# A change to a kernel

A Trainium2 kernel in raw Bass. Each change is traced through the code before it is run; then its result is given, and at the end why.

## The inputs

From the reference program:

~~~python
kernel_name = 'mk_decoder_preln_d1_seqx_r4_f8b758'
~~~

The reference program's inputs, by name, type and shape:

~~~text
x: float32 [16, 128, 256]
ctx_512: float32 [16, 128, 128]
L0_attn_w_qkv: float32 [3072, 256]
L0_attn_w_proj: float32 [256, 1024]
L0_attn_b_proj: float32 [256]
L0_xattn_Wq: float32 [256, 1024]
L0_xattn_Wk: float32 [128, 1024]
L0_xattn_Wv: float32 [128, 1024]
L0_xattn_Wo: float32 [1024, 256]
L0_xattn_bo: float32 [256]
L0_ffn_wi_w: float32 [1024, 256]
L0_ffn_wo_w: float32 [256, 1024]
L0_ffn_lora_As: float32 [8, 16, 256]
L0_ffn_lora_Bs: float32 [8, 1024, 16]
L0_ffn_top_k_indices: int32 [2]
L0_ffn_top_k_values: float32 [2]
~~~

## The kernel

This version passes the check below. Parts that the changes do not touch are left out, as marked.

~~~python
import numpy as np
import concourse.bass as bass
from concourse import mybir
from concourse.alu_op_type import AluOpType as ALU
F32 = mybir.dt.float32
F32R = mybir.dt.float32r
BF16 = mybir.dt.bfloat16
I16 = mybir.dt.int16
I32 = mybir.dt.int32
ACT = mybir.ActivationFunctionType
AX = mybir.AxisListType.X
P = 128
B, NT, D = 16, 128, 256
H, DH = 16, 64
E = H * DH
F = 1024
CTX = 128
RANK = 16
GB = 4
G = B // GB
TOK = GB * NT
KD = D // P
NP = H // 2
NF = F // P
NQ = 4
STEP = 256
QW = E // NQ
# ... lines 28 to 31 left out
def sbuf_map(nc):
    state = {"at": (nc.sbuf_base + 63) // 64 * 64}
    def place(name, shape, dtype, at=None):
        nbytes = int(np.prod(shape[1:])) * mybir.dt.size(dtype)
        nbytes = (nbytes + 31) // 32 * 32
        if at is None:
            at = state["at"]
            state["at"] = at + nbytes
        return nc.alloc_sbuf_tensor_at(name, list(shape), dtype, offset=at), at, at + nbytes
    return place, state
BLOCKS = 3 * NP
LAG = 3
def build(nc, x, ctxT, wqk, wv, wp, b_proj, wB, bo, wiT, wdT, lora_A, lora_AT, lora_BT, top_i, top_v, out):
    place, mem = sbuf_map(nc)
    def sb(name, shape, dtype, at=None):
        return place(name, shape, dtype, at)[0]
    x_sb = sb("x_sb", [P, B, D], F32)
    region_a = mem["at"]
    wqk_hi = sb("wqk_hi", [P, NP, KD, 2, P], F32R)
    wqk_lo, wqk_at, _ = place("wqk_lo", [P, NP, KD, 2, P], F32R)
    wv_hi = sb("wv_hi", [P, NQ, KD, QW], F32R)
    wv_lo, wv_at, _ = place("wv_lo", [P, NQ, KD, QW], F32R)
    region_p = mem["at"]
# ... lines 55 to 66 stand in the diff
    xnT_lo = sb("xnT_lo", [P, KD, TOK], F32R)
    v_sb = sb("v_sb", [P, GB, E], F32)
    q_sb = sb("q_sb", [P, 2, TOK], F32)
    k_sb = sb("k_sb", [P, 2, TOK], F32)
    e_sb = sb("e_sb", [P, 2, 8, NT], F32)
    p_int, p_at, _ = place("p_int", [P, 2, 8, NT], I16)
    s_sgn, s_at, _ = place("s_sgn", [P, 2, TOK], BF16)
    la0_raw, _, nxt = place("la0_raw", [96, D], F32, at=p_at)
    la0, _, nxt = place("la0", [96, D], F32R, at=nxt)
    o_sgn = sb("o_sgn", [P, TOK], BF16)
    aT_sb = sb("aT_sb", [P, 8, NT], F32)
    oT_hi = sb("oT_hi", [P, TOK], F32R)
    oT_lo = sb("oT_lo", [P, TOK], F32R)
    sgn = sb("sgn", [P, 2, TOK], BF16)
    ri = sb("ri", [P, 2, TOK], I16)
    near = sb("near", [P, TOK], F32)
    si = sb("si", [P, 2, TOK], I16)
    oi = sb("oi", [P, TOK], I16)
    zi = sb("zi", [P, 2, TOK], I16)
    ident = sb("ident", [P, P], F32)
    ident_b = sb("ident_b", [P, P], BF16)
    bias_a = sb("bias_a", [P, D], F32)
    bn_st = sb("bn_st", [P, GB, 6], F32)
    mv = sb("mv", [P, GB, 2], F32)
    veps = sb("veps", [P, GB], F32)
    rstd = sb("rstd", [P, GB], F32)
    mhalf = sb("mhalf", [P, GB], F32)
    sums = sb("sums", [P, 8], F32)
    rsum = sb("rsum", [P, 2, 8], F32)
    rsc = sb("rsc", [P, 2, 8], F32)
    neg_max = sb("neg_max", [P, 8], F32)
    bias_b = sb("bias_b", [P, D], F32)
# ... lines 99 to 111 stand in the diff
    wd_hi, wd_lo, wd_raw = (w[:, 2:4, :].rearrange("p a (f d) -> p (a f) d", d=D) for w in (cw_hi, cw_lo, cw_raw))
    lb1T, _, nxt = place("lb1T", [96, F], F32R, at=region_p)
    lb2T, _, nxt = place("lb2T", [96, F], F32R, at=nxt)
    laT_hi, _, nxt = place("laT_hi", [P, KD, P], F32R, at=nxt)
    laT_lo, _, nxt = place("laT_lo", [P, KD, P], F32R, at=nxt)
    lb_raw, _, nxt = place("lb_raw", [96, F], F32, at=nxt)
    la_raw, _, nxt = place("la_raw", [P, KD, 2 * RANK], F32, at=nxt)
# ... lines 119 to 129 stand in the diff
    y_ps = banks[0:2]
    proj_ps = banks[2:4]
    s_ps = banks[4:6]
    t_ps = banks[6]
    o_ps = banks[7]
    one_ps, v_ps = banks[2], banks[3]
    pT_ps = (banks[3], banks[6])
    low_ps = banks[2]
    up_ps = banks[4:8]
    last_ps = banks[0:4]
    def sem(name):
        return nc.alloc_semaphore(name)
    ld_x = [None] + [sem(f"ld_x{g}") for g in range(1, G)]
    ld_x0 = [sem(f"ld_x0_{b}") for b in range(GB)]
    ld_qk = [sem(f"ld_qk{s}") for s in range(NP)]
    ld_v = [sem(f"ld_v{q}") for q in range(NQ)]
    lh_qk = [None] + [sem(f"lh_qk{s}") for s in range(1, NP)]
# ... lines 147 to 158 stand in the diff
    b_z, b_xb, b_x = sem("b_z"), sem("b_xb"), sem("b_x")
    g_la, g_la0, g_lb, cw_done = sem("g_la"), sem("g_la0"), sem("g_lb"), sem("cw_done")
    m_mm, m_sum, m_hi = (sem(n) for n in ("m_mm", "m_sum", "m_hi"))
    c_t, c_thi, c_tlo, c_u, c_u2 = (sem(n) for n in ("c_t", "c_thi", "c_tlo", "c_u", "c_u2"))
    c_g0, c_r1, c_g, c_ghi, c_glo, c_y0, c_dn, c_x = (
        sem(n) for n in ("c_g0", "c_r1", "c_g", "c_ghi", "c_glo", "c_y0", "c_dn", "c_x"))
    c_y, c_xb = sem("c_y"), sem("c_xb")
    g_const, g_rstd = sem("g_const"), sem("g_rstd")
    idb = sem("idb")
    ln_bn, ln_mv, ln_xn, ln_T, ln_hi, ln_lo = (sem(n) for n in ("ln_bn", "ln_mv", "ln_xn", "ln_T", "ln_hi", "ln_lo"))
    g_veps = sem("g_veps")
    a_blk, a_sgn, a_ri, a_fx = sem("a_blk"), sem("a_sgn"), sem("a_ri"), sem("a_fx")
    a_S, a_ssgn, a_si, a_clip, a_e = (sem(n) for n in ("a_S", "a_ssgn", "a_si", "a_clip", "a_e"))
    a_rs, a_rsc, a_p, a_T, a_aT = (sem(n) for n in ("a_rs", "a_rsc", "a_p", "a_T", "a_aT"))
    a_av, a_osgn, a_oi, a_ohi, a_olo, a_pj = (sem(n) for n in ("a_av", "a_osgn", "a_oi", "a_ohi", "a_olo", "a_pj"))
    a_z, a_zn, a_zi, a_zf, a_x = (sem(n) for n in ("a_z", "a_zn", "a_zi", "a_zf", "a_x"))
    g_bias = sem("g_bias")
    def wait(eng, s, value):
        if isinstance(value, int) and value <= 0:
            return
        eng.wait_ge(s, value)
    LOW_ORDER = (("qk", 1), ("qk", 2), ("v", 1), ("qk", 3), ("qk", 4), ("v", 2), ("p", 0), ("qk", 5), ("p", 1),
                 ("qk", 6), ("v", 3), ("p", 2), ("qk", 7), ("p", 3))
    def low_count(kind, i):
        return LOW_ORDER.index((kind, i)) + 1
    def low_part(kind, i):
        if kind == "p":
            return (w[:, 2 * i:2 * i + 2, :].rearrange("p a d -> p (a d)") for w in (wp_raw, wp_hi, wp_lo))
        if kind == "v":
# ... lines 188 to 196 stand in the diff
        @block.sync
        def _(sp):
            def load_x(g):
                sp.dma_start(x_sb[:, g * GB:(g + 1) * GB, :],
                             x[g * GB:(g + 1) * GB].rearrange("b p d -> p b d")).then_inc(ld_x[g], 16)
            for b in range(2):
                sp.dma_start(x_sb[:, b, :], x[b]).then_inc(ld_x0[b], 16)
            sp.dma_start(wqk_raw[:, 0, :, :, :], wqk[:, 0, :, :, :]).then_inc(ld_qk[0], 16)
            sp.wait_ge(ld_qk[0], 16)
            for kind, i in LOW_ORDER:
                if kind == "qk":
                    sp.dma_start(wqk_raw[:, i, :, :, :], wqk[:, i, :, :, :]).then_inc(ld_qk[i], 16)
                elif kind == "v":
                    sp.dma_start(wv_raw[:, i, :, :], wv[:, i, :, :]).then_inc(ld_v[i], 16)
                elif i == 0:
                    sp.dma_start(wp_raw[:, :, :], wp).then_inc(ld_wp, 16)
                if (kind, i) == ("qk", 4):
                    load_x(1)
            sp.dma_start(bias_a[:, :], b_proj.partition_broadcast(P)).then_inc(ld_b, 16)
            for g in range(2, G):
                load_x(g)
            sp.dma_start(bias_b[:, :], bo.partition_broadcast(P)).then_inc(ld_bb, 16)
# ... lines 219 to 249 stand in the diff
                             x_sb[:, 2 * n:2 * n + 2, :]).then_inc(out_done, 16)
            for b in range(0, GB, 2):
                sp.wait_ge(c_xb, b + 1)
                sp.dma_start(out[(G - 1) * GB + b], x_sb[:, (G - 1) * GB + b, :]).then_inc(out_done, 16)
            sp.wait_ge(out_done, 16 * (2 * G - 2 + GB))
        @block.gpsimd
        def _(pool):
            def load_high(kind, i):
                if kind == "v":
                    nc.gpsimd.dma_start(wv_hi[:, i, :, :], wv[:, i, :, :]).then_inc(lh_v[i], 16)
# ... lines 260 to 263 left out
            def minus_high(lo, raw, hi, width):
                for c in range(0, width, STEP):
                    last = nc.gpsimd.tensor_tensor(lo[:, c:c + STEP], raw[:, c:c + STEP], hi[:, c:c + STEP].bitcast(F32),
                                                   ALU.subtract)
                return last
            def make_low(kind, i):
# ... lines 270 to 273 left out
                minus_high(lo, raw, hi, 512).then_inc(w_lo, 1)
# ... lines 275 to 299 left out
            def a_limited(g, j):
# ... lines 301 to 304 left out
                nc.gpsimd.tensor_scalar(near[:, :], raw_b[:, j * TOK:(j + 1) * TOK], 0.5, -0.5, ALU.min,
                                        ALU.max).then_inc(a_zn, 1)
            def a_add_rows(g, j):
# ... lines 308 to 310 left out
                nc.gpsimd.tensor_scalar(raw_b[:, j * TOK:(j + 1) * TOK], zi[:, j, :], LOW, 1.0 / FIX, ALU.max,
# ... lines 312 to 314 left out
                for b in range(2):
                    xx = x_sb[:, bass.ds((g - 1) * GB + 2 * j + b, 1), :].rearrange("p a d -> p (a d)")
                    i = nc.gpsimd.tensor_tensor(xx, xx, raw_b[:, j * TOK + b * D:j * TOK + (b + 1) * D], ALU.add)
                i.then_inc(a_x, 1)
            def a_slot(g, s, first=False, last=False):
# ... lines 320 to 322 left out
                    inv_std(g + 1, scaled=not last)
                if not (first and s == 0):
                    a_weights(NP * g + s - 1, (s - 1) % 2)
                if first and s == 5:
                    pool.wait_ge(ld_b, 16)
                    nc.gpsimd.tensor_scalar(bias_a[:, :], bias_a[:, :], FIX, 0.0, ALU.mult, ALU.add).then_inc(g_bias, 1)
                    pool.wait_ge(g_bias, 1)
                if not first and s == 3:
                    a_limited(g, 0)
                if not first and s == 4:
# ... lines 333 to 344 stand in the diff
            inv_std(0, scaled=True)
            for part in LOW_ORDER[0:6]:
                load_high(*part)
            pool.wait_ge(ln_xn, 1)
            for part in LOW_ORDER[0:3]:
                make_low(*part)
            for part in LOW_ORDER[6:9]:
                load_high(*part)
            pool.wait_ge(a_clip, 2)
            for part in LOW_ORDER[3:5]:
                make_low(*part)
            nc.gpsimd.sem_inc(a_x, 2)
            for s in range(NP):
                a_slot(0, s, first=True)
                if s == 0:
                    for part in LOW_ORDER[9:]:
                        load_high(*part)
                if s < 5:
# ... lines 363 to 369 stand in the diff
                for s in range(NP):
                    a_slot(g, s)
            for s in range(NP):
                a_slot(G - 1, s, last=True)
            a_weights(NP * G - 1, 1)
            def b_weights(n, half):
                wait(pool, b_rs, n + 1)
                wait(pool, b_T, n - 1)
                nc.gpsimd.sem_inc(g_tick, 1)
# ... lines 379 to 381 left out
            def b_add_bias(g, j):
# ... lines 383 to 387 left out
                for b in range(2):
                    xx = x_sb[:, bass.ds(g * GB + 2 * j + b, 1), :].rearrange("p a d -> p (a d)")
                    i = nc.gpsimd.tensor_tensor(xx, xx, bias_b[:, :], ALU.add)
                i.then_inc(b_xb, 1)
            def b_add_rows(g, j):
# ... lines 393 to 395 left out
                for b in range(2):
                    xx = x_sb[:, bass.ds((g - 1) * GB + 2 * j + b, 1), :].rearrange("p a d -> p (a d)")
                    i = nc.gpsimd.tensor_tensor(xx, xx, raw_b[:, j * TOK + b * D:j * TOK + (b + 1) * D], ALU.add)
                i.then_inc(b_x, 1)
            def merged_low(c):
# ... lines 401 to 403 left out
                i = minus_high(lo, raw, hi, TOK)
                if c % 2 == 1:
                    i.then_inc(cw_done, 1)
            def b_slot(g, s, first=False, merging=False):
# ... lines 408 to 417 left out
                if s == 2 and not first and not merging:
                    pool.wait_ge(ld_wd, 16)
                    pool.wait_ge(lh_wd, 16)
                    raw, hi, lo = (w[:, bass.ds(g, 1), :].rearrange("p a f -> p (a f)") for w in (cw_raw, cw_hi, cw_lo))
                    minus_high(lo, raw, hi, F).then_inc(cw_done, 1)
# ... lines 423 to 426 left out
                if merging:
                    if s == 0:
                        pool.wait_ge(ld_lb, 16 * 6)
                        pool.wait_ge(g_lb, 2)
                        nc.gpsimd.tensor_copy(lb1T[:, :], lb_raw[:, :]).then_inc(g_lb, 1)
                    if s == 1:
                        pool.wait_ge(g_lb, 3)
                        pool.wait_ge(b_xb, 4)
                        for c in range(0, F, STEP):
                            i = nc.gpsimd.tensor_tensor(lb1T[64:96, c:c + STEP], lb_raw[64:96, c:c + STEP],
                                                        lb1T[64:96, c:c + STEP].bitcast(F32), ALU.subtract)
# ... lines 438 to 444 left out
            for s in range(NP):
                b_slot(0, s, first=True)
                if s == 0:
                    nc.gpsimd.dma_start(wd_hi[:, :, :], wdT).then_inc(lh_wd, 16)
                if s == 6:
                    pool.wait_ge(ld_la, 32)
                    for j in range(4):
                        i = nc.gpsimd.tensor_copy(laT_hi[:, :, 32 * j:32 * j + 32], la_raw[:, :, :])
                    i.then_inc(g_la, 1)
                    pool.wait_ge(g_la, 1)
                    for j in range(4):
                        i = nc.gpsimd.tensor_tensor(laT_lo[:, :, 32 * j:32 * j + 32], la_raw[:, :, :],
                                                    laT_hi[:, :, 32 * j:32 * j + 32].bitcast(F32), ALU.subtract)
                    i.then_inc(cw_done, 1)
                    pool.wait_ge(ld_la0, 16 * 3)
                    nc.gpsimd.tensor_copy(la0[:, :], la0_raw[:, :]).then_inc(g_la0, 1)
                    pool.wait_ge(g_la0, 2)
                    nc.gpsimd.tensor_tensor(la0[32:64, :], la0_raw[32:64, :], la0[32:64, :].bitcast(F32),
                                            ALU.subtract).then_inc(g_la0, 1)
                    pool.wait_ge(g_la0, 3)
                if s == 3:
                    pool.wait_ge(a_T, NP * G)
                    nc.gpsimd.memset(la0_raw[:, :], 0.0).then_inc(g_la0, 1)
                    nc.gpsimd.memset(lora_sign[:, :], 1.0).then_inc(g_lb, 1)
                    pool.wait_ge(g_lb, 1)
                    for j in range(3):
                        i = nc.gpsimd.memset(lora_sign[32 * j:32 * j + RANK, :], -1.0)
# ... lines 472 to 475 left out
            with pool.Fori(2, G) as g:
# ... lines 477 to 482 left out
            for j in range(2):
                xx = x_sb[:, (G - 1) * GB + 2 * j:(G - 1) * GB + 2 * j + 2, :].rearrange("p a d -> p (a d)")
                nc.gpsimd.tensor_tensor(xx, xx, raw_b[:, j * TOK:(j + 1) * TOK], ALU.add).then_inc(b_x, 1)
# ... lines 486 to 488 left out
        def _(pe):
            def split3(out_, w_pair, m_pair, first, last, **kw):
                (wh, wl), (mh, ml) = w_pair, m_pair
                pe.matmul(out_, wl, mh, start=first, stop=False, **kw)
                pe.matmul(out_, wh, ml, start=False, stop=False, **kw)
                return pe.matmul(out_, wh, mh, start=False, stop=last, **kw)
            pe.wait_ge(g_warm, 1)
            def keep_busy(count):
                for _ in range(count):
# ... lines 498 to 508 left out
            def a_block_free(g, m):
                if m < 2:
                    wait(pe, ln_lo, 2 * g + 1 + m)
                else:
                    wait(pe, a_ri, BLOCKS * g + m - 1)
            def a_block(g, m, weights):
                a_block_free(g, m)
                for kt in range(KD):
                    if m == 0 and kt == 1:
                        wait(pe, ln_lo, 2 * g + 2)
                    last = split3(proj_ps[m % 2][:, :], [w[:, kt, :] for w in weights],
                                  [t[:, kt, :] for t in (xnT_hi, xnT_lo)], kt == 0, kt == KD - 1)
                last.then_inc(a_blk, 1)
            def a_rows(g, s):
                m = 3 * s + 2
                a_block_free(g, m)
                for i in range(2):
                    b = 2 * (s % 2) + i
                    for kt in range(KD):
                        last = split3(proj_ps[m % 2][:, i * QW:(i + 1) * QW],
                                      [t[:, kt, b * P:(b + 1) * P] for t in (xnT_hi, xnT_lo)],
                                      [w[:, s // 2, kt, :] for w in (wv_hi, wv_lo)], i == 0 and kt == 0, kt == KD - 1,
                                      skip_group_check=True)
# ... lines 532 to 549 left out
            def project_out(n, p, ready, done, weights, y_free, batches=range(GB)):
# ... lines 551 to 553 left out
                for b in batches:
                    first = p == 0 and b % 2 == 0
                    last = split3(y_ps[b // 2][:, (b % 2) * D:(b % 2 + 1) * D],
                                  [t[:, b * P:(b + 1) * P] for t in (oT_hi, oT_lo)],
                                  [w[:, p, :] for w in weights], first, p == NP - 1, skip_group_check=True)
# ... lines 559 to 571 left out
            def a_slot(g, s, first=False):
# ... lines 573 to 580 left out
                def project(batches=range(GB)):
                    if not (first and s <= LAG):
# ... lines 583 to 585 left out
                        project_out(n - LAG - 1, p, a_olo, a_pj, (wp_hi, wp_lo), (a_z, 2 * g), batches)
# ... lines 587 to 594 left out
                if lagged:
                    p = (s - LAG) % NP
                    gg = g if s >= LAG else g - 1
                    a_attend(n - LAG, p, BLOCKS * gg + 6 * (p // 2) + 6)
                if s == NP - 1:
                    normed_T(g + 1, lambda: wait(pe, a_ri, BLOCKS * (g + 1)))
                a_scores(n, s, BLOCKS * g + 3 * s + 2)
            normed_T(0, lambda: None)
            keep_busy(5)
            pe.wait_ge(w0_lo, 1)
            pe.wait_ge(idb, 1)
            for s in range(NP):
                a_slot(0, s, first=True)
# ... lines 608 to 614 stand in the diff
                    wait(pe, b_k, NP * g + s)
                    for kt in range(KD):
                        last = split3(one_ps[:, :], [w[kt][:, s * P:(s + 1) * P] for w in (wq_hi, wq_lo)],
# ... lines 618 to 635 stand in the diff
                if isinstance(n, int) and n == 0:
                    wait(pe, a_aT, NP * G)
                wait(pe, b_pT, n)
                for hh in range(2):
                    if hh == 1 and summed:
                        pe.wait_ge(m_sum, summed)
                    for b in range(GB):
                        last = pe.transpose(pT_ps[hh][:, b * P:(b + 1) * P], p_f[:, half, GB * hh + b, :], ident[:, :])
                last.then_inc(b_T, 1)
            def b_attend(n, p, v_count):
                wait(pe, b_pT, n + 1)
                wait(pe, b_v, v_count)
# ... lines 648 to 656 left out
            def b_scores(g, n, s):
                wait(pe, b_q, n + 1)
                wait(pe, b_k, n + 1)
# ... lines 660 to 670 left out
            def b_merge(c):
                if c == 0:
                    pe.wait_ge(g_la0, 3)
                    pe.wait_ge(g_lb, 4)
                kt, half = c // 2, c % 2
                pe.matmul(pT_ps[1][:, :], la0[:, kt * P:(kt + 1) * P], lb1T[:, half * TOK:(half + 1) * TOK],
                          start=True, stop=True).then_inc(m_mm, 1)
            def b_slot(g, s, first=False, drain=False, merging=False):
                n = NP * g + s
                lagged = not (first and s < LAG) and not (drain and s >= LAG)
                def transposes():
                    if first and s < LAG:
                        a_transpose(NP * G + s - LAG, (s - LAG) % 2)
                    if lagged:
                        if s == 0:
                            wait(pe, ln_lo, 2 * (G + g) + 2)
                        if s > 0 and not drain:
                            wait(pe, b_v, NP * g + s)
                        b_transpose(n - LAG, (s - LAG) % 2, s - 3 if merging and s > 3 else 0)
                def project(batches=range(GB)):
                    p = (s - LAG - 1) % NP
                    if first and s <= LAG:
                        project_out(NP * G + s - LAG - 1, p, a_olo, a_pj, (wp_hi, wp_lo), None, batches)
                    else:
                        project_out(n - LAG - 1, p, b_olo, b_pj, (wo_hi, wo_lo),
                                    (a_z, 2 * G) if first else (b_z, 2 * g), batches)
                def attend():
                    if first and s < LAG:
                        p = NP + s - LAG
                        a_attend(NP * G + s - LAG, p, BLOCKS * (G - 1) + 6 * (p // 2) + 6)
# ... lines 701 to 737 left out
                        b_merge(s - 3)
                    b_block(g, s, "k")
                attend()
                if s == NP - 1:
                    def free():
                        wait(pe, b_k, n + 1)
                        wait(pe, b_v, n + 1)
                    normed_T(G + g + 1, free)
                b_scores(g, n, s)
            for s in range(NP):
# ... lines 748 to 754 stand in the diff
                wait(pe, ln_lo, 2 * (2 * G + g) + 2)
                if first:
                    pe.wait_ge(cw_done, 5)
                    pe.wait_ge(b_k, NP * G)
                for kt in range(KD):
                    last = split3(low_ps[:, :], [w[:, kt, :] for w in (laT_hi, laT_lo)],
                                  [t[:, kt, :] for t in (xnT_hi, xnT_lo)], kt == 0, kt == KD - 1)
                last.then_inc(c_t, 1)
            def c_up(g, s):
                if isinstance(g, int) and g == 0:
                    pe.wait_ge(*(((b_e, NP * G),) * 2 + ((b_pT, NP * G), (b_olo, NP * G)))[s % 4])
                wait(pe, c_r1, NF * g + s - 3)
                for kt in range(KD):
                    last = split3(up_ps[s % 4][:, :], [w[:, kt, s * P:(s + 1) * P] for w in (wi_hi, wi_lo)],
                                  [t[:, kt, :] for t in (xnT_hi, xnT_lo)], kt == 0, kt == KD - 1)
                last.then_inc(c_u, 1)
            def c_low_rank(g, p, n):
# ... lines 772 to 774 left out
                pe.matmul(up_ps[p % 4][:, :], lb2T[:, p * P:(p + 1) * P], lowT[:, :], start=False, stop=True,
                          skip_group_check=True).then_inc(c_u2, 1)
            for s in range(LAG):
                b_slot(G, s, drain=True)
            def c_slot(g, s, first=False, last=False, drain=False):
# ... lines 780 to 786 left out
                if not (first and s < 3):
# ... lines 788 to 794 left out
                    for b in range(GB):
                        bank, col = (last_ps[b], 0) if last_group else (y_ps[b // 2], (b % 2) * D)
                        last = split3(bank[:, col:col + D],
                                      [t[p % 2][:, b * P:(b + 1) * P] for t in (tile_hi, tile_lo)],
                                      [w[:, p, :] for w in (wd_hi, wd_lo)],
                                      p == 0 and (b % 2 == 0 or last_group), p == NF - 1, skip_group_check=True)
# ... lines 801 to 816 left out
            with pe.Fori(1, G - 1) as g:
# ... lines 818 to 824 left out
        def _(act):
# ... lines 826 to 828 left out
            for kind, raw_in in (("qk", ld_qk[0]), ("v", ld_v[0])):
                act.wait_ge(raw_in, 16)
                raw, hi, _ = low_part(kind, 0)
                nc.scalar.copy(hi, raw).then_inc(w0_hi, 1)
            def xnT_high(n):
                for kt in range(KD):
                    wait(act, ln_T, 2 * n + kt + 1)
                    nc.scalar.copy(xnT_hi[:, kt, :], proj_ps[kt][:, :]).then_inc(ln_hi, 1)
            def sign_of(g, m):
                wait(act, a_blk, BLOCKS * g + m + 1)
                wait(act, a_ri, BLOCKS * g + m - 1)
# ... lines 840 to 859 left out
            def a_out_high(n):
                wait(act, a_oi, n + 1)
                wait(act, a_pj, n)
                nc.scalar.copy(oT_hi[:, :], oi[:, :]).then_inc(a_ohi, 1)
# ... lines 864 to 888 left out
            with act.Fori(1, G) as g:
                for s in range(NP):
                    a_slot(g, s)
            def b_y_out(g):
# ... lines 893 to 897 left out
                for j in range(2):
                    nc.scalar.copy(raw_b[:, j * TOK:(j + 1) * TOK], y_ps[j][:, :]).then_inc(b_z, 1)
            def merged_high(c):
                act.wait_ge(m_sum, c + 1)
                kt, half = c // 2, c % 2
                nc.scalar.copy(cw_hi[:, kt, half * TOK:(half + 1) * TOK],
                               cw_raw[:, kt, half * TOK:(half + 1) * TOK]).then_inc(m_hi, 1)
            def b_slot(g, s, first=False, drain=False, merging=False):
                n = NP * g + s
                lagged = not (first and s < LAG) and not (drain and s >= LAG)
                def exps(hh):
                    if hh == 0:
                        if first and s in (1, 2):
                            wait(act, a_p, NP * G - 2 + s)
                        wait(act, b_p, n - 2)
                        wait(act, b_rs, n - 1)
                    wait(act, b_mx, 2 * n - 1 + hh)
                    for t in range(GB * hh, GB * hh + GB):
                        last = nc.scalar.activation(e_sb[:, (s - 1) % 2, t, :], s_ps[hh][:, (t % 4) * P:(t % 4 + 1) * P], ACT.Exp,
                                                    bias=neg_max[:, t:t + 1], scale=-1.0,
                                                    accum_out=sums[:, t:t + 1])
                    if hh == 1:
# ... lines 920 to 929 stand in the diff
                    wait(act, b_blk, BLOCKS * g + 3 * s + 1)
                    if first and s < 2:
                        wait(act, a_S, 2 * (NP * G + s) - 2)
                    nc.scalar.activation(q_sb[:, s % 2, :], one_ps[:, :], ACT.Copy, scale=-DH ** -0.5).then_inc(b_q, 1)
                if first and s < LAG:
                    a_weightsT(NP * G + s - LAG)
                if first and s == 0:
                    a_exp(NP * G - 1, 1, 0)
                    a_exp(NP * G - 1, 1, 1)
# ... lines 939 to 947 left out
                if lagged:
                    wait(act, b_av, n - LAG + 1)
                    if first and s == LAG:
                        wait(act, a_pj, NP * G)
                    wait(act, b_pj, n - LAG)
                    nc.scalar.copy(oT_hi[:, :], o_ps[:, :]).then_inc(b_ohi, 1)
# ... lines 954 to 963 left out
            with act.Fori(2, G) as g:
                for s in range(NP):
                    b_slot(g, s)
            def c_low_high(g):
                wait(act, c_t, g + 1)
                nc.scalar.copy(lowT[:, :], low_ps[0:96, :]).then_inc(c_thi, 1)
# ... lines 970 to 973 left out
            def c_slot(g, s, first=False, last=False, drain=False):
# ... lines 975 to 984 left out
                if not (first and s < 1) and not (drain and s >= 1):
# ... lines 986 to 989 left out
                    nc.scalar.copy(tile_hi[p % 2][:, :], hid[:, p % 2, :]).then_inc(c_ghi, 1)
# ... lines 991 to 994 left out
            with act.Fori(1, G - 1) as g:
# ... lines 996 to 1004 left out
        def _(dve):
            V = nc.vector
            def norm_stats(n, g, batches=range(GB)):
                for b in batches:
                    i = V.bn_stats(bn_st[:, b, :], x_sb[:, bass.ds(g * GB + b, 1), :].rearrange("p a d -> p (a d)"))
                if GB - 1 in batches:
                    i.then_inc(ln_bn, 1)
            def add_last_rows(b):
                wait(dve, c_y, b + 1)
                xx = x_sb[:, (G - 1) * GB + b, :]
                V.tensor_tensor(xx, xx, last_ps[b][:, 0:D], ALU.add).then_inc(c_xb, 1)
            def add_rows(gp, j, z, done):
                xx = x_sb[:, bass.ds(gp * GB + 2 * j, 2), :].rearrange("p a d -> p (a d)")
                V.tensor_tensor(xx, xx, z, ALU.add).then_inc(done, 1)
            def norm_moments():
                for b in range(GB):
                    i = V.bn_aggr(mv[:, b, :], bn_st[:, b, :])
                i.then_inc(ln_mv, 1)
            def norm_apply(n, g, T_count, batches=range(GB)):
                wait(dve, T_count[0], T_count[1])
                wait(dve, g_rstd, n + 1)
                for b in batches:
                    i = V.tensor_scalar(xn[:, b, :], x_sb[:, bass.ds(g * GB + b, 1), :].rearrange("p a d -> p (a d)"),
                                        mv[:, b, 0:1], rstd[:, b:b + 1], ALU.subtract, ALU.mult)
# ... lines 1029 to 1037 left out
            V.tensor_tensor(lo, raw, hi.bitcast(F32), ALU.subtract).then_inc(w0_lo, 1)
            norm_apply(0, 0, (ln_T, 0))
            dve.wait_ge(g_const, 4)
            V.tensor_copy(ident_b[:, :], ident[:, :]).then_inc(idb, 1)
            def xnT_low(n):
                for kt in range(KD):
                    wait(dve, ln_hi, 2 * n + kt + 1)
                    V.tensor_tensor(xnT_lo[:, kt, :], proj_ps[kt][:, :], xnT_hi[:, kt, :].bitcast(F32),
                                    ALU.subtract).then_inc(ln_lo, 1)
            def to_int(g, m):
                wait(dve, a_sgn, BLOCKS * g + m + 1)
                wait(dve, a_fx, BLOCKS * g + m - 1)
                V.scalar_tensor_tensor(ri[:, m % 2, :], sgn[:, m % 2, :], -0.5, proj_ps[m % 2][:, :],
                                       ALU.mult, ALU.add).then_inc(a_ri, 1)
            def clipped(g, m, dst, src, scale):
                wait(dve, a_ri, BLOCKS * g + m + 1)
                V.tensor_scalar(dst, src, LOW, scale, ALU.max, ALU.mult).then_inc(a_fx, 1)
# ... lines 1055 to 1063 left out
            def v_rows(s):
                return v_sb[:, 2 * (s % 2):2 * (s % 2) + 2, QW * (s // 2):QW * (s // 2) + QW]
            def a_out(n):
                wait(dve, a_osgn, n + 1)
                wait(dve, a_olo, n)
                V.scalar_tensor_tensor(oi[:, :], o_sgn[:, :], -0.5, o_ps[:, :], ALU.mult, ALU.add).then_inc(a_oi, 1)
            def a_out_low(n):
                wait(dve, a_pj, n)
                wait(dve, a_ohi, n + 1)
                V.tensor_tensor(oT_lo[:, :], oi[:, :], oT_hi[:, :].bitcast(F32), ALU.subtract).then_inc(a_olo, 1)
            def a_recip(n, half):
                wait(dve, a_e, 2 * n + 2)
                wait(dve, a_rsc, n - 1)
                V.reciprocal(rsum[:, half, :], sums[:, :]).then_inc(a_rs, 1)
            def y_out(g):
                wait(dve, a_pj, NP * g)
                wait(dve, a_x, 2 * g)
                bias = bias_a[:, :].rearrange("p (a d) -> p a d", a=1).broadcast_to([P, 2, D])
                for j in range(2):
                    V.tensor_tensor(raw_b[:, j * TOK:(j + 1) * TOK].rearrange("p (a d) -> p a d", a=2),
                                    y_ps[j][:, :].rearrange("p (a d) -> p a d", a=2), bias, ALU.add).then_inc(a_z, 1)
            def round_y(g, j):
                count = 2 * (g - 1) + j + 1
                wait(dve, a_zn, count)
                V.scalar_tensor_tensor(zi[:, j, :], raw_b[:, j * TOK:(j + 1) * TOK], GROW, near[:, :], ALU.mult,
                                       ALU.subtract).then_inc(a_zi, 1)
# ... lines 1090 to 1099 left out
            def a_slot(g, s, first=False):
# ... lines 1101 to 1127 left out
                for i in range(2):
                    wait(dve, a_ssgn, 2 * n + i + 1)
                    V.scalar_tensor_tensor(si[:, i, :], s_sgn[:, i, :], -0.5, s_ps[i][:, :], ALU.mult,
                                           ALU.add).then_inc(a_si, 1)
                for i in range(2):
                    wait(dve, a_si, 2 * n + i + 1)
                    V.tensor_scalar(si[:, i, :], si[:, i, :], LOW, None, ALU.max).then_inc(a_clip, 1)
            dve.wait_ge(w0_hi, 2)
            raw, hi, lo = low_part("v", 0)
            V.tensor_tensor(lo, raw, hi.bitcast(F32), ALU.subtract).then_inc(w0_lo, 1)
# ... lines 1138 to 1140 left out
            with dve.Fori(1, G) as g:
                for s in range(NP):
                    a_slot(g, s)
            def c_expert0(g, s, n):
                wait(dve, c_u, n + 1)
                wait(dve, c_g, n - 1)
                V.tensor_scalar(hid0[:, s % 2, :], up_ps[s % 4][:, :], 0.0, top_sb[:, 0:1], ALU.max,
                                ALU.mult).then_inc(c_g0, 1)
            def b_v_rows(g, s):
                wait(dve, b_blk, BLOCKS * g + 3 * s + 2)
                V.tensor_copy(v_rows(s), v_ps[:, :].rearrange("p (a c) -> p a c", a=2)).then_inc(b_v, 1)
            def merged_sum(c):
                if c == 0:
                    dve.wait_ge(ld_wi, 16)
# ... lines 1155 to 1157 left out
                V.tensor_tensor(w, w, pT_ps[1][:, :], ALU.add).then_inc(m_sum, 1)
            def b_k_rows(g, s):
                n = NP * g + s
                if isinstance(n, int) and n < 2:
                    wait(dve, a_S, 2 * (NP * G + s) - 2)
                wait(dve, b_S, 2 * n - 2)
                wait(dve, b_blk, BLOCKS * g + 3 * s + 3)
                V.tensor_copy(k_sb[:, s % 2, :], one_ps[:, :]).then_inc(b_k, 1)
            def b_slot(g, s, first=False, drain=False, merging=False):
                n = NP * g + s
                lagged = not (first and s < LAG) and not (drain and s >= LAG)
                if (not (first and s == 0)) and not (drain and s >= 1):
                    for hh in range(2):
                        wait(dve, b_S, 2 * n - 1 + hh)
# ... lines 1172 to 1180 stand in the diff
                    wait(dve, b_T, n - LAG + 1)
                    if first and s == LAG:
                        wait(dve, a_av, NP * G)
                    wait(dve, b_av, n - LAG)
                    for hh in range(2):
                        V.tensor_copy(aT_sb[:, GB * hh:GB * hh + GB, :].rearrange("p a t -> p (a t)"),
                                      pT_ps[hh][:, :]).then_inc((b_pT0, b_pT)[hh], 1)
                if drain and s == LAG - 1:
                    for up in range(2):
                        c_expert0(0, up, up)
# ... lines 1191 to 1211 left out
                if (not (first and s == 0)) and not (drain and s >= 1):
# ... lines 1213 to 1216 left out
                    V.reciprocal(rsum[:, (s - 1) % 2, :], sums[:, :]).then_inc(b_rs, 1)
# ... lines 1218 to 1223 left out
                if lagged:
                    wait(dve, b_ohi, n - LAG + 1)
                    V.tensor_tensor(oT_lo[:, :], o_ps[:, :], oT_hi[:, :].bitcast(F32), ALU.subtract).then_inc(b_olo, 1)
# ... lines 1227 to 1234 left out
            with dve.Fori(2, G) as g:
# ... lines 1236 to 1238 left out
            def c_low_low(g):
                wait(dve, c_thi, g + 1)
                V.tensor_tensor(lowT[32:64, :], low_ps[32:64, :], lowT[32:64, :].bitcast(F32),
                                ALU.subtract).then_inc(c_tlo, 1)
# ... lines 1243 to 1246 left out
            def c_slot(g, s, first=False, last=False, drain=False):
# ... lines 1248 to 1255 left out
                if not (first and s < 2) and not (drain and s >= 2):
                    p = (s - 2) % NF
                    wait(dve, c_ghi, n - 1)
                    V.tensor_tensor(tile_lo[p % 2][:, :], hid[:, p % 2, :], tile_hi[p % 2][:, :].bitcast(F32),
                                    ALU.subtract).then_inc(c_glo, 1)
                if s == NF - 1 and not last:
                    xnT_low(2 * G + g + 1)
                if not (first and s < 1) and not (drain and s >= 1):
# ... lines 1264 to 1266 left out
                    V.scalar_tensor_tensor(hid[:, p % 2, :], relu1[:, :], top_sb[:, 1:2], hid0[:, p % 2, :], ALU.mult,
# ... lines 1268 to 1286 left out
            with dve.Fori(1, G - 1) as g:
# ... lines 1288 to 1293 left out
INPUTS = ["x", "ctx_512", "L0_attn_w_qkv", "L0_attn_w_proj", "L0_attn_b_proj", "L0_xattn_Wq", "L0_xattn_Wk",
          "L0_xattn_Wv", "L0_xattn_Wo", "L0_xattn_bo", "L0_ffn_wi_w", "L0_ffn_wo_w", "L0_ffn_lora_As",
          "L0_ffn_lora_Bs", "L0_ffn_top_k_indices", "L0_ffn_top_k_values"]
def kernel(**inputs):
    import concourse.bacc as bacc
    from concourse.bass_utils import run_bass_kernel_spmd
    nc = bacc.Bacc("TRN2", target_bir_lowering=False, num_devices=1)
    given = {name: np.asarray(inputs[name]) for name in INPUTS}
    w_qkv = given["L0_attn_w_qkv"].reshape(3, NP, P, KD, P)
    laid_out = {
        "x": given["x"],
        "ctxT": given["ctx_512"].reshape(B * NT, CTX).T,
        "wqk": w_qkv[0:2].transpose(4, 1, 3, 0, 2),
        "wv": w_qkv[2].reshape(NQ, QW, KD, P).transpose(3, 0, 2, 1),
# ... lines 1308 to 1315 stand in the diff
        "lora_A": given["L0_ffn_lora_As"],
        "lora_AT": given["L0_ffn_lora_As"].reshape(-1, RANK, KD, P).transpose(0, 3, 2, 1),
        "lora_BT": given["L0_ffn_lora_Bs"].transpose(0, 2, 1),
        "top_i": given["L0_ffn_top_k_indices"],
        "top_v": given["L0_ffn_top_k_values"],
    }
    arrays, args = {}, []
    for name, a in laid_out.items():
        a = np.ascontiguousarray(a)
        arrays[f"in_{name}"] = a
        args.append(nc.dram_tensor(f"in_{name}", a.shape, mybir.dt.from_np(a.dtype), kind="ExternalInput").ap())
    out = nc.dram_tensor("out", (B, NT, D), F32, kind="ExternalOutput").ap()
# ... lines 1328 to 1330 left out
~~~

## The check

Each version is built for the chip and then run in the instruction-level simulator with its race detector on. The run must end, and the outputs must be finite and agree with the reference within bounds. A version can fail by a data race, a semaphore race, a deadlock, NaN or inf, wrong values, a read of memory that it has not written, or a refusal by the build. The simulator fills memory that was never written with NaN and refuses most reads of bytes that still belong to an earlier tile. The race detector takes semaphore waits and drains, with what follows from them, as order. Queue order serves between TensorE's matmuls and transposes, except in the row-tile case below; on another engine it does not order a compute instruction's write after an earlier compute instruction's read, whatever the distance. It also counts as data races, when nothing orders them, two engines on one PSUM bank and 32-partition quadrant, reads included; two matmuls from different row tiles of one tiling mode into one bank and quadrant; and two Pool instructions in which different Q7 cores both read or both write the same 16 partitions, the cores being counted from each operand's start partition. A wait on an engine's compute instruction covers its earlier compute instructions. Most reads of SBUF or PSUM bytes last written under another tensor's name are refused, padding included.

## Change 1, to the kernel above

~~~diff
--- before.py
+++ after.py
@@ -55,12 +55,13 @@
     wp_hi = sb("wp_hi", [P, NP, D], F32R)
     wp_lo, wp_at, _ = place("wp_lo", [P, NP, D], F32R)
     region_b = mem["at"]
-    wB_hi = sb("wB_hi", [P, 6, E], F32R)
-    wB_lo, wB_at, _ = place("wB_lo", [P, 6, E], F32R)
+    wB_hi = sb("wB_hi", [P, 4, E], F32R)
+    wB_at = mem["at"]
     wqk_raw = sb("wqk_raw", [P, NP, KD, 2, P], F32, at=wqk_at)
     wv_raw = sb("wv_raw", [P, NQ, KD, QW], F32, at=wv_at)
     wp_raw = sb("wp_raw", [P, NP, D], F32, at=wp_at)
-    wB_raw = sb("wB_raw", [P, 6, E], F32, at=wB_at)
+    wB_raw = sb("wB_raw", [P, 6, E], F32)
+    wB_lo = sb("wB_lo", [P, 4, E], F32R, at=wB_at)
     raw_b = sb("raw_b", [P, E], F32)
     xn = sb("xn", [P, GB, D], F32)
     xnT_hi = sb("xnT_hi", [P, KD, TOK], F32R)
@@ -99,13 +100,11 @@
     growth = sb("growth", [P, 8], F32)
     lora_sign = sb("lora_sign", [96, 1], F32)
     top_sb = sb("top_sb", [P, 2], F32)
+    idx_sb = sb("idx_sb", [1, 2], I32)
     cw_hi, _, nxt = place("cw_hi", [P, 4, F], F32R, at=region_a)
     cw_lo, cw_at, nxt = place("cw_lo", [P, 4, F], F32R, at=nxt)
     p_f, _, nxt = place("p_f", [P, 2, 8, NT], F32, at=nxt)
-    cT_raw, _, nxt = place("cT_raw", [P, TOK], F32, at=nxt)
-    cT_hi, _, nxt = place("cT_hi", [P, TOK], F32R, at=nxt)
-    cT_lo, _, nxt = place("cT_lo", [P, TOK], F32R, at=nxt)
-    idx_sb, _, nxt = place("idx_sb", [1, 2], I32, at=nxt)
+    cT_sb, _, nxt = place("cT_sb", [P, G, TOK], F32, at=nxt)
     assert nxt <= region_p
     cw_raw = sb("cw_raw", [P, 4, F], F32, at=cw_at)
     wi_hi, wi_lo, wi_raw = (w[:, 0:2, :] for w in (cw_hi, cw_lo, cw_raw))
@@ -119,11 +118,12 @@
     assert nxt <= region_b
     hid0, _, nxt = place("hid0", [P, 2, TOK], F32, at=region_b)
     relu1, _, nxt = place("relu1", [P, TOK], F32, at=nxt)
-    hid, _, nxt = place("hid", [P, 2, TOK], F32, at=nxt)
     lowT, _, nxt = place("lowT", [96, TOK], F32R, at=nxt)
+    assert nxt <= region_b + 4 * 2 * E
+    hid, _, nxt = place("hid", [P, 2, TOK], F32, at=wB_at + 4 * 4 * E)
     oT2_hi, _, nxt = place("oT2_hi", [P, TOK], F32R, at=nxt)
     oT2_lo, _, nxt = place("oT2_lo", [P, TOK], F32R, at=nxt)
-    assert nxt <= region_b + 4 * 4 * E
+    assert nxt <= wB_at + 4 * 6 * E
     tile_hi, tile_lo = (oT2_hi, oT_hi), (oT2_lo, oT_lo)
     assert mem["at"] <= nc.sbuf_usable_end, mem["at"] - nc.sbuf_usable_end
     banks = [nc.alloc_psum_tensor(f"bank{i}", [P, 512], F32) for i in range(8)]
@@ -147,12 +147,12 @@
     lh_v = [None] + [sem(f"lh_v{q}") for q in range(1, NQ)]
     lh_wp, lh_wB, lh_wd = (sem(n) for n in ("lh_wp", "lh_wB", "lh_wd"))
     ld_wp, ld_b, ld_bb, ld_top, out_done = (sem(n) for n in ("ld_wp", "ld_b", "ld_bb", "ld_top", "out_done"))
-    ld_wB, ld_ctx, ld_idx = sem("ld_wB"), sem("ld_ctx"), sem("ld_idx")
+    ld_wB, ld_idx = sem("ld_wB"), sem("ld_idx")
+    ld_ctx = [sem(f"ld_ctx{g}") for g in range(G)]
     ld_wi, ld_wd, ld_la, ld_la0, ld_lb = (sem(n) for n in ("ld_wi", "ld_wd", "ld_la", "ld_la0", "ld_lb"))
     g_warm = sem("g_warm")
     w0_hi, w0_lo, w_lo, wB_done, g_tick = sem("w0_hi"), sem("w0_lo"), sem("w_lo"), sem("wB_done"), sem("g_tick")
-    b_chi, b_clo, b_blk, b_q, b_k, b_v = (
-        sem(n) for n in ("b_chi", "b_clo", "b_blk", "b_q", "b_k", "b_v"))
+    b_blk, b_q, b_k, b_v = (sem(n) for n in ("b_blk", "b_q", "b_k", "b_v"))
     b_pT0 = sem("b_pT0")
     b_S, b_mx, b_e, b_rs, b_p, b_T = (sem(n) for n in ("b_S", "b_mx", "b_e", "b_rs", "b_p", "b_T"))
     b_pT, b_av, b_ohi, b_olo, b_pj = (sem(n) for n in ("b_pT", "b_av", "b_ohi", "b_olo", "b_pj"))
@@ -188,9 +188,8 @@
             return (w[:, i, :, :].rearrange("p k c -> p (k c)") for w in (wv_raw, wv_hi, wv_lo))
         return (w[:, i, :, :, :].rearrange("p k a c -> p (k a c)") for w in (wqk_raw, wqk_hi, wqk_lo))
     wq_hi, wq_lo = ([w[:, i, :] for i in range(KD)] for w in (wB_hi, wB_lo))
-    wk_hi, wk_lo = wB_hi[:, 2, :], wB_lo[:, 2, :]
-    wvB_hi, wvB_lo = wB_hi[:, 3, :], wB_lo[:, 3, :]
-    wo_hi, wo_lo = (w[:, 4:6, :].rearrange("p a (t d) -> p (a t) d", d=D) for w in (wB_hi, wB_lo))
+    wkB, wvB = wB_raw[:, 4, :], wB_raw[:, 5, :]
+    wo_hi, wo_lo = (w[:, 2:4, :].rearrange("p a (t d) -> p (a t) d", d=D) for w in (wB_hi, wB_lo))
     def merge_chunk(c):
         return slice(c // 2, c // 2 + 1), slice(TOK * (c % 2), TOK * (c % 2) + TOK)
     with nc.Block() as block:
@@ -219,31 +218,28 @@
             sp.dma_start(top_sb[:, :], top_v.partition_broadcast(P)).then_inc(ld_top, 16)
             sp.dma_start(wB_raw[:, :, :], wB).then_inc(ld_wB, 16)
             sp.wait_ge(a_blk, BLOCKS * (G - 1) + 18)
-            sp.dma_start(cT_raw[:, :], ctxT[:, 0:TOK]).then_inc(ld_ctx, 16)
+            for g in range(G - 1):
+                sp.dma_start(cT_sb[:, g, :], ctxT[:, g * TOK:(g + 1) * TOK]).then_inc(ld_ctx[g], 16)
             sp.wait_ge(a_blk, BLOCKS * G)
+            sp.dma_start(cT_sb[:, G - 1, :], ctxT[:, (G - 1) * TOK:G * TOK]).then_inc(ld_ctx[G - 1], 16)
             sp.dma_start(idx_sb[:, :], top_i.rearrange("(a k) -> a k", a=1)).then_inc(ld_idx, 16)
-            for g in range(G):
-                if g > 0:
-                    wait(sp, b_clo, g)
-                    sp.dma_start(cT_raw[:, :], ctxT[:, g * TOK:(g + 1) * TOK]).then_inc(ld_ctx, 16)
-                else:
-                    sp.dma_start(wi_raw[:, :, :], wiT).then_inc(ld_wi, 16)
-                    sp.dma_start(wd_raw[:, :, :], wdT).then_inc(ld_wd, 16)
-                    sp.wait_ge(a_pj, NP * G)
-                    sp.wait_ge(ld_idx, 16)
-                    for k in range(2):
-                        expert = sp.value_load(idx_sb[0:1, k:k + 1], min_val=0, max_val=lora_AT.shape[0] - 1)
-                        sp.dma_start(la_raw[:, :, k * RANK:(k + 1) * RANK],
-                                     lora_AT[bass.ds(expert, 1), :, :, :].rearrange("a p k r -> p (a k) r")).then_inc(ld_la, 16)
-                        if k == 0:
-                            sp.wait_ge(g_la0, 1)
-                        for j in range(3):
-                            at = 32 * j + k * RANK
-                            if k == 0:
-                                sp.dma_start(la0_raw[at:at + RANK, :],
-                                             lora_A[bass.ds(expert, 1), :, :].rearrange("a r d -> (a r) d")).then_inc(ld_la0, 16)
-                            sp.dma_start(lb_raw[at:at + RANK, :],
-                                         lora_BT[bass.ds(expert, 1), :, :].rearrange("a r f -> (a r) f")).then_inc(ld_lb, 16)
+            sp.dma_start(wi_raw[:, :, :], wiT).then_inc(ld_wi, 16)
+            sp.dma_start(wd_raw[:, :, :], wdT).then_inc(ld_wd, 16)
+            sp.wait_ge(a_pj, NP * G)
+            sp.wait_ge(ld_idx, 16)
+            for k in range(2):
+                expert = sp.value_load(idx_sb[0:1, k:k + 1], min_val=0, max_val=lora_AT.shape[0] - 1)
+                sp.dma_start(la_raw[:, :, k * RANK:(k + 1) * RANK],
+                             lora_AT[bass.ds(expert, 1), :, :, :].rearrange("a p k r -> p (a k) r")).then_inc(ld_la, 16)
+                if k == 0:
+                    sp.wait_ge(g_la0, 1)
+                for j in range(3):
+                    at = 32 * j + k * RANK
+                    if k == 0:
+                        sp.dma_start(la0_raw[at:at + RANK, :],
+                                     lora_A[bass.ds(expert, 1), :, :].rearrange("a r d -> (a r) d")).then_inc(ld_la0, 16)
+                    sp.dma_start(lb_raw[at:at + RANK, :],
+                                 lora_BT[bass.ds(expert, 1), :, :].rearrange("a r f -> (a r) f")).then_inc(ld_lb, 16)
             for n in range(2 * G - 2):
                 sp.wait_ge(c_x, n + 1)
                 sp.dma_start(out[2 * n:2 * n + 2].rearrange("b p d -> p b d"),
@@ -333,12 +329,7 @@
                     a_limited(g, 1)
                 if not first and s in (4, 5):
                     a_add_rows(g, s - 4)
-                if last and s == 6:
-                    pool.wait_ge(ld_ctx, 16)
-                    nc.gpsimd.tensor_copy(cT_hi[:, :], cT_raw[:, :]).then_inc(b_chi, 1)
-                    pool.wait_ge(b_chi, 1)
-                    minus_high(cT_lo, cT_raw, cT_hi, TOK).then_inc(b_clo, 1)
-                if not first and s in (0, 2):
+                if not first and not last and s in (0, 2):
                     chunk = 2 * (g - 1) + s // 2
                     raw, hi, lo = (w[:, bass.ds(chunk, 1), :].rearrange("p a e -> p (a e)") for w in (wB_raw, wB_hi, wB_lo))
                     minus_high(lo, raw, hi, E).then_inc(wB_done, 1)
@@ -363,7 +354,7 @@
                     for part in LOW_ORDER[5 + (0, 1, 3, 5, 7)[s]:5 + (1, 3, 5, 7, 9)[s]]:
                         make_low(*part)
                 if s == 3:
-                    nc.gpsimd.dma_start(wB_hi[:, :, :], wB).then_inc(lh_wB, 16)
+                    nc.gpsimd.dma_start(wB_hi[:, 0:4, :], wB[:, 0:4, :]).then_inc(lh_wB, 16)
             pool.wait_ge(ld_wB, 16)
             pool.wait_ge(lh_wB, 16)
             with pool.Fori(1, G - 1) as g:
@@ -608,7 +599,7 @@
             with pe.Fori(1, G) as g:
                 for s in range(NP):
                     a_slot(g, s)
-            pe.wait_ge(wB_done, 6)
+            pe.wait_ge(wB_done, 4)
             def b_block(g, s, what):
                 if what == "q":
                     wait(pe, ln_lo, 2 * (G + g) + 2)
@@ -618,18 +609,16 @@
                                       [t[:, kt, :] for t in (xnT_hi, xnT_lo)], kt == 0, kt == KD - 1)
                 elif what == "k":
                     wait(pe, b_q, NP * g + s + 1)
-                    last = split3(one_ps[:, :], [w[:, s * P:(s + 1) * P] for w in (wk_hi, wk_lo)],
-                                  [t[:, :] for t in (cT_hi, cT_lo)], True, True)
+                    last = pe.matmul(one_ps[:, :], wkB[:, s * P:(s + 1) * P], cT_sb[:, g, :], start=True, stop=True)
                 else:
                     wait(pe, b_pT0, NP * g + s - LAG + 1)
                     if s == 0:
-                        wait(pe, b_clo, g + 1)
+                        pe.wait_ge(ld_ctx[g], 16)
                     col = QW * (s // 2)
                     for i in range(2):
                         b = 2 * (s % 2) + i
-                        last = split3(v_ps[:, i * QW:(i + 1) * QW], [t[:, b * P:(b + 1) * P] for t in (cT_hi, cT_lo)],
-                                      [w[:, col:col + QW] for w in (wvB_hi, wvB_lo)], i == 0, True,
-                                      skip_group_check=True)
+                        last = pe.matmul(v_ps[:, i * QW:(i + 1) * QW], cT_sb[:, g, b * P:(b + 1) * P], wvB[:, col:col + QW],
+                                         start=i == 0, stop=True, skip_group_check=True)
                 last.then_inc(b_blk, 1)
             def b_transpose(n, half, summed=0):
                 wait(pe, b_p, n + 1)
@@ -748,7 +737,7 @@
                 b_slot(0, s, first=True)
             for s in range(NP):
                 b_slot(1, s, merging=True)
-            with pe.Fori(2, G) as g:
+            for g in range(2, G):
                 for s in range(NP):
                     b_slot(g, s)
             def c_low(g, first):
@@ -920,10 +909,6 @@
                         last.then_inc(b_e, 1)
                 ahead = s == 0 and not first and not drain
                 if not drain:
-                    if s == 0 and not first:
-                        wait(act, ld_ctx, 16 * (g + 1))
-                        wait(act, b_blk, BLOCKS * g)
-                        nc.scalar.copy(cT_hi[:, :], cT_raw[:, :]).then_inc(b_chi, 1)
                     if ahead:
                         exps(0)
                     wait(act, b_S, 2 * n - 2)
@@ -1172,9 +1157,6 @@
                         half = slice(GB * hh, GB * hh + GB)
                         V.tensor_reduce(neg_max[:, half], s_ps[hh][:, :].rearrange("p (a t) -> p a t", a=GB), AX,
                                         ALU.min).then_inc(b_mx, 1)
-                if s == 0 and not first and not drain:
-                    wait(dve, b_chi, g + 1)
-                    V.tensor_tensor(cT_lo[:, :], cT_raw[:, :], cT_hi[:, :].bitcast(F32), ALU.subtract).then_inc(b_clo, 1)
                 if first and 1 <= s <= LAG:
                     a_out_low(NP * G + s - 1 - LAG)
                 if lagged:
@@ -1308,8 +1290,8 @@
         "wp": given["L0_attn_w_proj"].reshape(D, NP, P).transpose(2, 1, 0),
         "b_proj": given["L0_attn_b_proj"],
         "wB": np.concatenate([given["L0_xattn_Wq"].reshape(KD, P, E).transpose(1, 0, 2),
-                              given["L0_xattn_Wk"][:, None, :], given["L0_xattn_Wv"][:, None, :],
-                              given["L0_xattn_Wo"].reshape(NP, P, D).transpose(1, 0, 2).reshape(P, 2, E)], axis=1),
+                              given["L0_xattn_Wo"].reshape(NP, P, D).transpose(1, 0, 2).reshape(P, 2, E),
+                              given["L0_xattn_Wk"][:, None, :], given["L0_xattn_Wv"][:, None, :]], axis=1),
         "bo": given["L0_xattn_bo"],
         "wiT": given["L0_ffn_wi_w"].reshape(F, KD, P).transpose(2, 1, 0),
         "wdT": given["L0_ffn_wo_w"].reshape(D, NF, P).transpose(2, 1, 0),
~~~

### Trace

1. Hunks in order.
- SBUF: `wB_hi` goes from 6 to 4 blocks, `wB_raw` becomes the 6-block owner, and `wB_lo` has 4 blocks laid over it.
- `idx_sb` gets its own bytes; `cT_raw/hi/lo` become `cT_sb [P, G, TOK]` F32.
- `hid`, `oT2_hi`, `oT2_lo` move to `wB_at + 4*4*E`; `lowT` follows `relu1`.
- Semaphores: `b_chi`, `b_clo` go; `ld_ctx` becomes a list of 4.
- Views: `wkB`, `wvB` are raw blocks 4, 5; `wo` is blocks 2:4.
- SP: four context loads up front, the loop flattened.
- Pool: the context split and the chunks of the last group go; the `wB_hi` DMA covers 0:4.
- PE: `wB_done` 6 becomes 4; "k" and "v" use one F32 matmul each; `Fori(2, G)` is unrolled.
- ACT and DVE: the context split goes. Host: `wB` is reordered.

2. Overlay sizes. From `region_a`: `cw_hi` 16384, `cw_lo` 16384, `p_f` 8192, `cT_sb` 4·512·4 = 8192; total 49152. The region holds 16384+16384+8192+8192 = 49152, so `assert nxt <= region_p` holds exactly. `cT_sb` lies on `wv_lo`, slot g (2048 B) on quarter q = g.
At `region_b`: `hid0` 4096 + `relu1` 2048 + `lowT` 2048 = 8192 = 4·2·E. At `wB_at+16384`: `hid` 4096 + 2048 + 2048 = 8192, ending at `wB_at+24576`. Both asserts hold with equality. The total shrinks by 8192 less 32 for `idx_sb`.

3. Does a context load overwrite `wv_lo` still being read? Slots 0 to 2 load after `a_blk` ≥ 24·3+18 = 90. Count 90 is block m = 17, `a_rows` with s = 5, quarter 5//2 = 2, second pair of batches. Quarters 0, 1, 2 are finished; matmuls complete in program order per the Trainium skill's TensorE page. Slot 3 loads after `a_blk` ≥ 96, when s = 7 (quarter 3) is done. Pool's writes of `wv_lo` precede those PE reads. Closed by `sp.wait_ge(a_blk, BLOCKS * (G - 1) + 18)` for slots 0 to 2, and by `sp.wait_ge(a_blk, BLOCKS * G)`, which stands before the slot 3 load.

4. Low parts. `chunk = 2*(g-1) + s//2` now runs for g = 1, 2 only: chunks 0, 1, 2, 3, which fit the 4-block `wB_hi` and `wB_lo`. Four increments meet `pe.wait_ge(wB_done, 4)`. `wB_at` is taken just before `wB_raw` is placed, so `lo` is at the same address as `raw`, an in-place subtract as before, and each raw block is read under its own name before `wB_lo` overwrites it. Blocks 4 and 5 are never covered by `wB_lo`.

5. Are `wkB`/`wvB` written and ordered before the PE reads? SP writes all six blocks with `ld_wB`; Pool does `pool.wait_ge(ld_wB, 16)` before the chunks that increment `wB_done`; PE waits for `wB_done` 4. The order follows transitively. Host order Wq(2), Wo(2), Wk, Wv matches blocks 0:2, 2:4, 4, 5.

6. Later overwrites. `hid` now covers raw block 4 (wk) and `oT2_*` block 5 (wv). Previously they covered `wB_hi` blocks 2 and 3, which were also wk and wv, with the same PE readers. The first `hid` write follows FFN results that PE issues after every "k" and "v" block, so those reads are finished. `lowT` moved from wk to the second half of wq block 1; its writer waits `c_t`, incremented by PE after all q blocks. `wo` in blocks 2:4 is uncovered, as it must be while the drain uses it.

7. Operands. `wkB` and `cT_sb` are both F32, 128 partitions, stationary 128 columns, moving 512 for "k" and 256 for "v", output within one bank. That is within the moving limit of 512 and one bank. F32 matmul loads its own weights. For "v", i = 0 starts and clears the bits of the whole bank over four quadrants; i = 1 with `start=False` meets clear bits in columns 256–511 and overwrites, then its internal passes accumulate. This agrees with the PSUM page. Dropping the three-term split loses no precision.

8. Context readiness. "v" at s = 0 waits `ld_ctx[g]` ≥ 16, one semaphore per load. "k" has no context wait; in the passing code it also read `cT_hi/lo` with no `b_clo` wait. The call order lies in left-out lines, but the printed `b_block(g, s, "k")` stands after the merge, at the end of that part, and its operands depended on the same "v" wait. The call positions are unchanged. `ld_ctx[g]` needs an integer: groups 0 and 1 are calls with integers and 2, 3 now come from `for g in range(2, G)`. Would drain index `ld_ctx[4]`? The old wait there would have asked for `b_clo` 5, more than the four increments, so no block call can be in drain.

9. Orders lost with the removed waits. ACT's `wait(act, b_blk, BLOCKS * g)`: `exps(0)` waits `b_mx`, which follows the scores that PE issues after the last "k" of the prior group; `q_sb` waits `b_blk` at `BLOCKS*g+1`. DVE's wait on `b_chi`: its following copies wait `b_T`, `b_av`, `b_ohi` themselves. PE's `b_clo`: at s = 0 bank 3 is guarded by `ln_lo` before the transposes and by `b_pT0` before "v"; bank 2 by `ln_lo` and `b_k` before "q" and by `b_q` before "k". Pool's `ld_ctx` wait implied only `a_blk` 90, too little to protect the wd load or `p_f`. `p_f` is protected through `b_rs`, which depends on scores issued after the a blocks. Some score waits are left out, but all b slots with s > 0 run without the removed ones.

10. SP progress. After the context and wi/wd loads, SP waits `a_pj`, `ld_idx`, then `g_la0` 1, which Pool sets in b slot 3 of group 0. That needs `ld_ctx[0]`, already issued, so no cycle forms. `idx_sb` is read after `ld_idx`. The output waits follow as before.

11. Unrolled PE loop. Integer n only makes `wait` skip nonpositive values, and n ≥ 16 here. `isinstance(n, int) and n == 0` stays false. Other engines' loops are their own and the increments per slot are equal.

12. Weighing: no fault was found. The riskiest access is the early DMA into `cT_sb` slots 1 and 2 over `wv_lo`, closed by `sp.wait_ge(a_blk, BLOCKS * (G - 1) + 18)`; next is `hid` over `wkB`, closed by PE order. The remaining doubt is orders hidden in left-out lines. The forecast is that the version passes.

Verdict before the run: it passes the check (chance of passing: 87 in 100).

### Result

The version passed the check. It also gave the right result on a Trainium2 chip.

## Why change 1 passed

A near version failed with a data race:

~~~text
RaceCondition: Single-core race (core 0)
WRITE(oT2_lo_117) without proper synchronization with prior op READ(wB_hi_56) which is PE instruction #3492, but this WRITE is only synchronized with PE instructions through #3480.
Prior Instruction I-4709 :  PE Matmult out=[dt.float32@bank1_set+256:[[512, 128], [1, 256]]] in=[dt.float32r@wB_hi_56_set+3840:[[4096, 128], [1, 256]], dt.float32r@oT_hi_76_set+384:[[512, 128], [1, 128]]] start_tensor_calc=False stop_tensor_calc=True tile_size=(128, 128) tile_position=(0, 0)  update:S[b_pj]++1
[cut]
~~~

From that version to this one:

~~~diff
--- before.py
+++ after.py
@@ -119,9 +119,10 @@
     hid0, _, nxt = place("hid0", [P, 2, TOK], F32, at=region_b)
     relu1, _, nxt = place("relu1", [P, TOK], F32, at=nxt)
-    hid, _, nxt = place("hid", [P, 2, TOK], F32, at=nxt)
     lowT, _, nxt = place("lowT", [96, TOK], F32R, at=nxt)
+    assert nxt <= region_b + 4 * 2 * E
+    hid, _, nxt = place("hid", [P, 2, TOK], F32, at=wB_at + 4 * 4 * E)
     oT2_hi, _, nxt = place("oT2_hi", [P, TOK], F32R, at=nxt)
     oT2_lo, _, nxt = place("oT2_lo", [P, TOK], F32R, at=nxt)
-    assert nxt <= region_b + 4 * 4 * E
+    assert nxt <= wB_at + 4 * 6 * E
     tile_hi, tile_lo = (oT2_hi, oT_hi), (oT2_lo, oT_lo)
     assert mem["at"] <= nc.sbuf_usable_end, mem["at"] - nc.sbuf_usable_end
~~~

The most fragile place is the FFN scratch laid over the cross-attention weights. The change reorders `wB` so that `wo` sits in blocks 2:4 of `wB_hi`, and the drain slots still read block 3 in `project_out` while the FFN starts.

The printed line that keeps this right is `hid, _, nxt = place("hid", [P, 2, TOK], F32, at=wB_at + 4 * 4 * E)`. It puts `hid`, `oT2_hi` and `oT2_lo` on raw blocks 4 and 5 (`wkB`, `wvB`), whose last readers are the "k" and "v" matmuls. `assert nxt <= region_b + 4 * 2 * E` holds `hid0`, `relu1` and `lowT` (4096 + 2048 + 2048 = 8192 bytes) inside the two wq blocks.

The near version chained `hid` after `relu1`, so by its sizes `oT2_lo` ran from byte 14336 to 16384 of `region_b`, inside block 3 (12288 to 16384). The message names that pair: a write of `oT2_lo` against PE #3492 reading `wB_hi` at `+3840`, incrementing `b_pj`, while the write was ordered only through #3480. In the kernel before the change the same offset was wv in block 3, read by earlier "v" matmuls, and `wo` lay in blocks 4:6.

The deciding rule, from the message: a write over bytes that another engine reads needs synchronization covering that read.

The trace in hindsight. Step 6 decided it: `wo` is uncovered while the drain uses it, and the new tiles lie over wk and wv. Step 12 ranked the `cT_sb` load first and `hid` over `wkB` second; the near version shows the overlay was the sharper risk.

False words: step 6, "Previously they covered `wB_hi` blocks 2 and 3". Before, `hid` followed `hid0` 4096 and `relu1` 2048, so it ran from 6144 to 10240: its first half lay on wq block 1 and only its second half on block 2, wk. `oT2_hi` and `oT2_lo` did fill block 3, wv.



Steps 8 and 9 lean on left-out slot lines for the call order and score waits; the pass settles those doubts for the simulator, and the chip run gave the right result.

To carry over. When a change reorders the blocks of a weight buffer that later scratch overlays by offset, recompute which block each scratch tile covers and check that the waits before its first write cover that block's last reader.
